# A change to a kernel

A Trainium2 kernel in raw Bass. Each change is traced through the code before it is run; then its result is given, and at the end why.

## The inputs

The reference program's inputs, by name, type and shape:

~~~text
x: float32 [8192, 64]
adj: int32 [8192, 8192]
L0_gnn_entity_embs: float32 [8192, 64]
L0_gnn_W: float32 [64, 64]
L0_gnn_a: float32 [128, 1]
L1_gnn_W: float32 [2, 64, 64]
L1_gnn_lin_w: float32 [2, 128, 32]
L1_gnn_lin_b: float32 [2, 32]
L1_gnn_attn: float32 [2, 32, 1]
L1_gnn_mlp_w: float32 [192, 64]
L1_gnn_mlp_b: float32 [64]
~~~

## The kernel

This version passes the check below. Parts that the changes do not touch are left out, as marked.

~~~python
from contextlib import ExitStack
import concourse.bass as bass
from concourse import mybir
ALU = mybir.AluOpType
ACT = mybir.ActivationFunctionType
F32 = mybir.dt.float32
BF16 = mybir.dt.bfloat16
FP8 = mybir.dt.float8e4
I32 = mybir.dt.int32
U8 = mybir.dt.uint8
U16 = mybir.dt.uint16
ONE8 = 56
AX = mybir.AxisListType.X
P = 128
N = 8192
C = 64
HID = 32
CE = C + 1
NT = N // P
BI = 512
RT = BI // P
NB = N // BI
CW = 1024
UNITS = N // CW * RT
MV = 4
MU = UNITS // MV
MT = NT // MV
NU = NB * UNITS
MR = 6
PRO = UNITS + 14
X_AT = 7
UB_AT = UNITS + 3
AFTER = 20
SS = 4
HB = 32
LV = 16
SPACE = 14
E_LOW = 22
EDGE_FLIP = 0x38383838
LEVELS = float(HB * LV - 2)
NLAYER = 3
ALPHA = 0.2
BIG = 9.0e15
EPS = 1e-5
QUAD = 4
PAIRLAG = 2
DEN = 2 * QUAD
DLAG = 3
ADDED = (0, 1, 2, 3, 4, 5)
ADDLAG = 15
DEN_ORDER = (0, 1, 2, 3, 4, 6, 5, 7)
ADDS = 6
RSTD_AT = 3
LAST_RING = 6
TS = 3 * QUAD
ES = 5
BANKS = (ES, ES + 1, ES)
AHEAD = 3
HALF = 64
ACT_TILES = ((2, 5), (), ())
ON_ACT = tuple(frozenset(j for j in range(AHEAD, NT) if j % 7 in ks) for ks in ACT_TILES)
WC = 2 * C + 2
SEQ_SETUP = 4
SEQ_START = 14
SEQ_HEAD = 12
SEQ_TAIL = (9, 5, 9)
T_EVAC = 4
T_DEN = 5
T_TURN = 8
T_A = 13
T_EXP = 15
T_B = 20
T_C = 23
T_HT = 24
T_HTE = 25
T_OUT = 27
T_OUTE = 28
T_Y = 35
T_D = 40
T_COL = 2
T_COLSUM = 4
T_COLRED = 10
T_COLTURN = 16
T_FSUM = 20
T_XOR = (29, 32, 39, 42)
T_HIST = (33, 36, 40, 43)
T_HCOPY = 45
T_FOLD = 47
T_HEAD = 51
T_HEADT = 56
T_ROWS = 57
T_UA = 63
def units_at(b):
    if b == 0:
        first, count = PRO, 2 * UNITS + AFTER - PRO
    else:
        first, count = (b + 1) * UNITS + AFTER, UNITS
    at = {}
    for k in range(count):
        if first + k < NU:
            at.setdefault(k * NT // count, []).append(first + k)
    return at
def build(nc, x, adj, ent, W0, a0, W12, lin_w, lin_b, attn, mlp_w, mlp_b, out):
    with ExitStack() as ctx:
        def sb(name, shape, dt=F32):
            return ctx.enter_context(nc.sbuf_tensor(name, shape, dt))
        def ps(name, shape, dt=F32):
            return ctx.enter_context(nc.psum_tensor(name, shape, dt))
        def sem(name):
            return ctx.enter_context(nc.semaphore(name))
        nt_d = [nc.dram_tensor(f"nt_d{m}", [NB, P, MT * BI], U8).ap() for m in range(MV)]
        u_d = nc.dram_tensor("u_d", [NLAYER, N], F32).ap()
        xy_d = nc.dram_tensor("xy_d", [2, N, 2 * C], F32).ap()
        def as_probs(a):
            return a.rearrange("p s w -> p (s w)").bitcast(F32).rearrange("p (s w) -> p s w", w=BI)
        nt = sb("nt", [P, 2, MV, MT * BI], U8)
        mi = sb("mi", [P, MR, 2 * CW], U8)
        edges = sb("edges", [P, 2, MT * BI], U8)
        stage = sb("stage", [P, SS, CW], I32)
        feat = sb("feat", [P, 2, NT, CE])
        prob = sb("prob", [P, TS, BI])
        ub = sb("ub", [P, 2, BI])
        cb = sb("cb", [P, 2, BI])
        ua = sb("ua", [P, 2, BI])
        xin = sb("xin", [P, RT, 2 * C])
        acc_s = sb("acc_s", [P, BI])
        halves = sb("halves", [P, CE])
        turnw = sb("turnw", [P, CE])
        diffs = xin[0:C, 3, :]
        g = sb("g", [P, RT, CE])
        z = sb("z", [P, RT, C])
        e = sb("e", [P, RT, C])
        hn = sb("hn", [P, RT, C])
        ht = sb("ht", [CE, BI])
        urow = sb("urow", [RT, P])
# ... lines 136 to 177 left out
        attc = sb("attc", [HID, 2, 2])
        wld = xin[0:C, 0:NLAYER, 0:C]
        ident = sb("ident", [P, P])
        identb = sb("identb", [P, P], BF16)
# ... lines 182 to 198 left out
        s_twe = sem("turning_weights_out")
        s_cs = sem("column_sums_by_strip")
        s_cse = sem("column_sums_out")
        s_ct = sem("column_sums_added")
        s_cr = sem("column_sums_reduced")
        s_colseq = sem("column_sum_steps")
        s_fs1 = sem("feature_sum_by_channel")
        s_fs1e = sem("feature_sum_by_channel_out")
        s_x0 = sem("x_landed")
        s_q0 = sem("a_spread")
        s_w0 = sem("w0row_done")
        s_w0e = sem("w0row_out")
        s_prep = sem("prep_steps")
        s_pt = sem("prep_turned")
        s_pte = sem("prep_turned_out")
        s_one = sem("ones_column_set")
        s_feat0 = sem("entity_features_landed")
        s_ust = sem("u_rows_stored")
        s_fsum = sem("feature_sum_done")
        s_fsume = sem("feature_sum_out")
        s_start = sem("layer_start_done")
        s_stage = [sem(f"adjacency_landed{i}") for i in range(SS)]
        s_mask = sem("mask_unit_made")
        s_turn = [sem(f"mask_turned{i}") for i in range(2 * MV)]
        s_xor = sem("edges_made")
        s_oneh = sem("levels_on_columns")
        s_cols = sem("score_columns_made")
        s_hist = sem("edges_counted")
        s_hse = sem("counts_out")
        s_fold = sem("counts_turned")
        s_mload = [sem(f"mask_loaded{i}") for i in range(2 * MV)]
        s_mst = [sem(f"mask_stored{i}") for i in range(2 * MV)]
        s_ub = [sem("ub_landed0"), sem("ub_landed1")]
        s_xin = sem("xin_landed")
        s_prime = sem("banks_primed")
        s_fill = sem("scores_started_by_dve")
        s_filla = sem("scores_started_by_act")
        s_z = sem("scores_masked")
        s_p = sem("probs_done")
        s_main = sem("probs_used")
        s_den = sem("probs_in_denominators")
        s_two = [sem(f"probs_added_by_two{i}") for i in range(ADDS)]
        s_setup = sem("setup_steps")
        s_startseq = sem("layer_start_steps")
        s_colm = sem("v_bounds_by_partition")
        s_cmt = sem("v_bounds_turned")
        s_dg = sem("v_bounds_on_diagonal")
        s_cms = sem("v_bounds_spread")
        s_headseq = sem("head_steps")
        s_tailseq = [sem(f"tail_steps{l}") for l in range(NLAYER)]
        s_split = sem("maxima_split")
        s_mt = sem("maxima_turned")
        s_mte = sem("maxima_rows_out")
        s_cb = sem("maxima_spread")
        s_cbe = sem("maxima_spread_out")
        s_ua = sem("ua_done")
        s_acce = sem("sums_out")
        s_dene = sem("denominators_out")
        s_gt = sem("sums_turned")
        s_ga = sem("tail_a_done")
        s_ex = sem("tail_exp_done")
        s_mom = sem("variance_done")
        s_rstd = sem("rstd_done")
        s_h = sem("features_done")
        s_htt = sem("features_turned")
        s_hte = sem("features_columns_out")
        s_om = sem("next_products")
        s_oe = sem("next_products_out")
        s_y = sem("output_sums_done")
        s_x1 = sem("x1_stored")
        s_mom2 = sem("last_variance_done")
        s_rstd2 = sem("last_rstd_done")
        s_fin = sem("result_done")
        s_out = sem("result_stored")
        def blk(l, b):
            return l * NB + b
        def tile(l, b, j):
            return (l * NB + b) * NT + j
        def half_block(buf, m, j):
            g, o = divmod(j, 2)
            v = buf.rearrange("p (g i o) -> p g o i", g=MT // 2, o=2)
            return v[:, g, o, :].bitcast(FP8)
        spare = stage[:, :, :].rearrange("p s w -> p (s w)").bitcast(U8).rearrange("p (e w) -> p e w", w=MT * BI)
        def edge_place(l, b, m):
            if l > 0 and b == 0 and m >= 2:
                return spare[:, m - 2, :]
            return edges[:, m % 2, :]
        def landed(l, b, m):
            if l == 0:
                return s_turn[b % 2 * MV + m], 16 * RT * (b // 2 + 1)
            return s_mload[b % 2 * MV + m], 16 * ((l - 1) * (NB // 2) + b // 2 + 1)
        def places(b, j):
            n = (b * NT + j) // QUAD % LAST_RING
            buf = (prob[:, :, :], prob[:, :, :], prob[:, :, :], as_probs(mi[:, 0:QUAD, :]),
                   as_probs(stage[:, :, :]), as_probs(stage[:, :, :]))[n]
            return buf, (0, QUAD, 2 * QUAD, 0, 0, QUAD)[n] + j % QUAD
        def weights(l, b, j):
            if l < 2:
                return prob[:, tile(l, b, j) % TS, :]
            buf, o = places(b, j)
            return buf[:, o, :]
        def added(b, g, h):
            n = 2 * (b * len(ADDED) + ADDED.index(g)) + h
            return s_two[n % ADDS], 16 * (n // ADDS + 1)
        def den_done(b, g):
            return dens(2, b, DEN_ORDER.index(g) + 1)
        def bank(l, j):
            n = j % BANKS[l]
            return den[:, :] if n == ES else eps[:, n, :]
        def freed(l, b, j):
            if j >= BANKS[l]:
                return tile(l, b, j) - BANKS[l] + 1
            k = l if b else l - 1
            last = max(i for i in range(NT) if i % BANKS[k] == j % BANKS[k])
            return tile(l, b, last) - NT + 1
        def den_blocks(l, b):
            return b if l == 0 else (l - 1) * NB + b
        def pairs(l, b, n):
            return (l * NB + b) * (NT // 2) + n
        def dens(l, b, n):
            return den_blocks(l, b) * (NT // DEN) + n
        def started(l, b, j, on_act):
            def some(k, n):
                return sum((i in ON_ACT[k]) == on_act for i in range(n))
            return NB * sum(some(k, NT) for k in range(l)) + b * some(l, NT) + some(l, j + 1)
        def ub_count(l, b, par):
            in_layer = 16 * ((b - par) // 2 + 1)
            return 16 * l * (NB // 2) + in_layer
        def blocks(body):
            for b in range(NB):
                body(b, b % 2, b < NB - 1, b > 0)
# ... lines 330 to 334 left out
        def _(sp):
            n_w = 0
            def w_load(dst, src):
                sp.dma_start(dst, src).then_inc(s_w, 16)
            def adj_load(h):
                b, u = divmod(h, UNITS)
                m, r, c = u // MU, u % MU // 2, u % 2
                if h >= SS:
                    sp.wait_ge(s_mask, h - SS + 1)
                sp.dma_start(stage[:, h % SS, :], adj_v[b, 2 * m + c, r]).then_inc(s_stage[h % SS], 16)
# ... lines 345 to 361 left out
            def ub_load(l, b, par):
                if not (l == 0 and b < 2):
                    sp.wait_ge(s_z, tile(l, b - 1, 0))
                sp.dma_start(ub[:, par, :], u_d[l:l + 1, bass.ds(b * BI, BI)].broadcast_to([P, BI])).then_inc(
                    s_ub[par], 16)
            def xin_load(l, b):
                sp.dma_start(xin[:, :, :], xy_v[l - 1, b]).then_inc(s_xin, 16)
            def xin_free(l, b):
                if b == 0 and l == 2:
                    return
                if l < 2:
                    sp.wait_ge(s_x1, 16 * blk(l, b))
                else:
                    sp.wait_ge(s_mom2, b)
            def turn(h):
                b, u = divmod(h, UNITS)
                par, m, r = b % 2, u // MU, u % MU // 2
                sp.wait_ge(s_mask, h + 1)
                if b >= 2 and r == 0:
                    sp.wait_ge(s_z, tile(0, b - 2, (m + 1) * MT))
                    sp.wait_ge(s_mst[par * MV + m], 16 * (b // 2))
                if (b, m, r) == (1, 0, 0):
                    sp.wait_ge(s_prep, 4)
                dst = nt[:, par, m, :].bitcast(U16).rearrange("p (g i) -> p g i", g=MT // 2)
                sp.dma_start_transpose(dst[:, :, r * P:(r + 1) * P],
                                       mi[:, h // 2 % MR, :].bitcast(U16)).then_inc(s_turn[par * MV + m], 16)
            def unit(h):
                if h + SS < NU:
                    adj_load(h + SS)
                if h % 2 == 1:
                    turn(h)
                if h % MU == 3 and h > MU:
                    store(h // MU - 1)
            def store(n):
                b, m = divmod(n, MV)
                par = b % 2
                sp.wait_ge(s_turn[par * MV + m], 16 * RT * (b // 2 + 1))
                sp.dma_start(nt_d[m][b], nt[:, par, m, :]).then_inc(s_mst[par * MV + m], 16)
            def mask_load(l, b, m):
                if b >= 2:
                    sp.wait_ge(s_z, tile(l, b - 2, (m + 1) * MT))
                sp.dma_start(nt[:, b % 2, m, :], nt_d[m][b]).then_inc(s_mload[b % 2 * MV + m], 16)
# ... lines 404 to 410 left out
            for l in range(NLAYER):
# ... lines 412 to 416 left out
                def body(b, par, head, tail):
# ... lines 418 to 420 left out
                    if l == 0:
                        ub_at = min((t for t in units_at(b) if t >= 10), default=NT)
                        for t, hs_ in sorted(units_at(b).items()):
                            if t == ub_at:
# ... lines 425 to 452 left out
        def _(pool):
# ... lines 454 to 470 left out
            def tail(l, b):
                if l == 0:
                    pool.wait_ge(s_mom, blk(l, b) + 1)
                    nc.gpsimd.tensor_tensor(rstd[:, :], mom2[:, :], half[:, :], ALU.pow).then_inc(s_rstd, 1)
                if l < 2:
                    pool.wait_ge(s_oe, 4 * blk(l, b) + 4)
                    nc.gpsimd.dma_start(u_d[l + 1, bass.ds(b * BI, BI)].rearrange("(r p) -> r p", p=P),
                                        urow[:, :]).then_inc(s_ust, 16)
                    pool.wait_ge(s_y, blk(l, b) + 1)
                    nc.gpsimd.dma_start(xy_v[l, b], xin[:, :, :]).then_inc(s_x1, 16)
            def last_rstd(b):
                pool.wait_ge(s_mom2, b + 1)
                nc.gpsimd.tensor_tensor(rstd[:, :], mom2[:, :], half[:, :], ALU.pow).then_inc(s_rstd2, 1)
            def result(b):
                pool.wait_ge(s_fin, b + 1)
                nc.gpsimd.dma_start(out_v[b], pj[:, :, :]).then_inc(s_out, 16)
            def add_probs(b, g):
                for h in range(2):
                    pool.wait_ge(s_main, pairs(2, b, 4 * g + 2 * h + 2))
                    buf, o = places(b, DEN * g + QUAD * h)
                    nc.gpsimd.dma_start(buf[:, o:o + 2, :], buf[:, o + 2:o + 4, :], accum_op=ALU.add).then_inc(
                        added(b, g, h)[0], 16)
            for l in range(2):
                for b in range(NB):
                    tail(l, b)
            for b in range(NB):
                for g in range(NT // DEN):
                    if g == RSTD_AT and b > 0:
                        last_rstd(b - 1)
                    if g in ADDED:
                        add_probs(b, g)
                    if g == RSTD_AT and b > 0:
                        result(b - 1)
            last_rstd(NB - 1)
            result(NB - 1)
        @block.scalar
        def _(act):
            for l in range(NLAYER):
                act.wait_ge(s_wt, l + 1)
                nc.scalar.activation(wt[:, l, 0:C], misc[0:C, 0:C], ACT.Copy).then_inc(s_wte, 1)
            for l in range(1, NLAYER):
                act.wait_ge(s_wuv, l)
                nc.scalar.activation(wcat[:, l - 1, C:C + 2], misc[0:CE, 0:2], ACT.Copy).then_inc(s_wcat, 1)
            act.wait_ge(s_tw, 1)
            nc.scalar.activation(turnw[:, 0:C], misc[:, 0:C], ACT.Copy).then_inc(s_twe, 1)
            act.wait_ge(s_w0, 1)
            nc.scalar.activation(w0row[:, :, :], misc[:, 0:2 * C].rearrange("p (s c) -> p s c", s=2),
                                 ACT.Copy).then_inc(s_w0e, 1)
            act.wait_ge(s_pt, 1)
            nc.scalar.activation(urow0, misc[0:NT, 0:P], ACT.Copy).then_inc(s_pte, 1)
            def start_scores(l, b, j, par):
                if not (l == 0 and b == 0 and j < ES):
                    act.wait_ge(s_p, freed(l, b, j))
                elif j == min(ON_ACT[l]):
                    act.wait_ge(s_prime, 1)
                if j == min(ON_ACT[l]):
                    act.wait_ge(s_ub[par], ub_count(l, b, par))
                nc.scalar.activation(bank(l, j), ub[:, par, :], ACT.Relu, bias=v8col[:, j:j + 1],
                                     scale=1.0 - ALPHA).then_inc(s_filla, 1)
            def probs(l, b, j):
                if l == 2 and j % DEN == 0:
                    ahead = LAST_RING * QUAD
                    if b == 0 and j == 0:
                        act.wait_ge(s_main, pairs(2, 0, 0))
                    elif b or j >= ahead:
                        c, i = divmod(b * NT + j - ahead, NT)
                        act.wait_ge(s_den, den_done(c, i // DEN))
                if l < 2 and tile(l, b, j) >= TS and j % 2 == 0:
                    old, i = divmod(tile(l, b, j) - TS, NT)
                    ol, ob = divmod(old, NB)
                    if ol == 1:
                        act.wait_ge(s_main, pairs(ol, ob, i // 2 + 1))
                    else:
                        act.wait_ge(s_den, dens(ol, ob, i // DEN + 1))
                act.wait_ge(s_z, tile(l, b, j) + 1)
                nc.scalar.activation(weights(l, b, j), bank(l, j), ACT.Exp,
                                     bias=v2col[:, j:j + 1]).then_inc(s_p, 1)
            def sums_out(l, b, par):
                act.wait_ge(s_main, pairs(l, b, NT // 2))
                nc.scalar.activation(acc_s[:, :], acc[:, :], ACT.Copy).then_inc(s_acce, 1)
            def denominators_out(l, b):
                act.wait_ge(s_den, dens(l, b, NT // DEN))
                nc.scalar.activation(den_s[:, :], den[:, :], ACT.Copy).then_inc(s_dene, 1)
            def tail_exp(l, b):
                act.wait_ge(s_ga, blk(l, b) + 1)
                nc.scalar.activation(e[:, :, :], e[:, :, :], ACT.Exp).then_inc(s_ex, 1)
            def columns_out(l, b):
                act.wait_ge(s_htt, blk(l, b) + 1)
                nc.scalar.activation(ht[0:C, :], misc[0:C, :], ACT.Copy).then_inc(s_hte, 1)
            def products_out(l, b, i):
                act.wait_ge(s_om, 4 * blk(l, b) + i + 1)
                if i < 2:
                    v = misc[:, 0:2 * WC].rearrange("p (r w) -> p r w", w=WC)
                    if l < 2:
                        d = (l + 1) % 2
                        if l == 0:
                            nc.scalar.activation(feat[:, d, bass.ds(b * RT + 2 * i, 2), 0:C - 1],
                                                 hn[:, 2 * i:2 * i + 2, 0:C - 1], ACT.Copy)
                        else:
                            nc.scalar.activation(feat[:, d, bass.ds(b * RT + 2 * i, 2), 0:C], v[:, :, 0:C], ACT.Copy)
                        nc.scalar.activation(vucol[:, d, :, bass.ds(b * RT + 2 * i, 2)].rearrange("p s r -> p r s"),
                                             v[:, :, C:C + 2], ACT.Copy)
                    if i == 0:
                        if l == 2 and not (b == 0):
                            act.wait_ge(s_out, 16 * b)
                        elif not (b == 0 and l == 0):
                            act.wait_ge(s_y, blk(l, b))
                    nc.scalar.activation(pj[:, 2 * i:2 * i + 2, :], v[:, :, C + 2:WC], ACT.Copy).then_inc(
                        s_oe, 3 if l == 2 and i == 1 else 1)
                elif l < 2:
                    act.wait_ge(s_ust, 16 + 16 * blk(l, b))
                    nc.scalar.activation(urow[:, :], misc[0:RT, 0:P], ACT.Copy).then_inc(s_oe, 2)
            def counts_out(l, b):
                act.wait_ge(s_hist, MV * (blk(l, b) + 1))
                nc.scalar.activation(hs[:, :], misc[:, :], ACT.Copy).then_inc(s_hse, 1)
            def maxima_out(l, b, par):
                act.wait_ge(s_mt, blk(l, b) + 1)
                nc.scalar.activation(mrow[0:3, par, :], miscb[0:3, 0:BI], ACT.Copy).then_inc(s_mte, 1)
            def rows_out(l, b, par):
                act.wait_ge(s_cb, blk(l, b) + 1)
                nc.scalar.activation(cb[:, par, :], misc[:, :], ACT.Copy).then_inc(s_cbe, 1)
            def tail_step(l, b, par, t):
                if t == T_EVAC:
                    sums_out(l, b, par)
                if t == T_DEN and l != 1:
                    denominators_out(l, b)
                if t == T_EXP:
                    tail_exp(l, b)
                if t == T_HTE:
                    columns_out(l, b)
                for i in range(3 if l < 2 else 2):
                    if t == T_OUTE + 2 * i:
                        products_out(l, b, i)
            for l in range(NLAYER):
                counts_out(l, 0)
                maxima_out(l, 0, 0)
                rows_out(l, 0, 0)
                def body(b, par, head, tail):
                    for t in range(NT):
                        if t > 0:
                            probs(l, b, t - 1)
                        elif tail:
                            probs(l, b - 1, NT - 1)
                        if t + AHEAD in ON_ACT[l]:
                            start_scores(l, b, t + AHEAD, par)
                        if tail:
                            tail_step(l, b - 1, 1 - par, t)
                        if b == 0 and t == T_COL:
                            act.wait_ge(s_cs, l + 1)
                            nc.scalar.activation(acc_s[:, :], misc[:, :], ACT.Copy).then_inc(s_cse, 1)
                        if b == 0 and l == 1 and t == T_FSUM:
                            act.wait_ge(s_fs1, 1)
                            nc.scalar.activation(acc_s[0:C, 0:P], misc[:, :][0:C, 0:P], ACT.Copy).then_inc(s_fs1e, 1)
                        if b == 0 and l == 1 and t == T_FSUM + 4:
                            act.wait_ge(s_fsum, 1)
                            nc.scalar.activation(fsum[:, :], misc[:, :][:, 0:CE], ACT.Copy).then_inc(s_fsume, 1)
                        if head and t == T_HCOPY:
                            counts_out(l, b + 1)
# ... lines 629 to 637 left out
        def _(pe):
# ... lines 639 to 667 left out
            def wait_started(l, b, j):
                on_act = j in ON_ACT[l]
                pe.wait_ge(s_filla if on_act else s_fill, started(l, b, j, on_act))
            def mask_cols(l, j, head, tail):
                first = j // 2 * 2 - 1
                whole = []
                if tail:
                    whole += [T_TURN, T_HT, T_OUT, T_OUT + 2] + [T_OUT + 4] * (l < 2)
                else:
                    whole += [T_COLSUM] + [T_COLTURN, T_FSUM + 2] * (l == 1)
                if head:
                    whole += [T_FOLD, T_HEADT, T_ROWS]
                return P if any(first <= t < first + 2 for t in whole) else HALF
            def mask_scores(l, b, j, par, cols):
                on_act = j in ON_ACT[l]
# ... lines 683 to 693 left out
            def count_edges(l, b, m):
                n = MV * blk(l, b) + m
                pe.wait_ge(s_xor, n + 1)
                for k in range(MT // 4):
                    for s in range(4):
                        j = 4 * k + s
                        mm = nc.tensor.matmul(misc[s * HB:(s + 1) * HB, :], oneh[:, m * MT + j, :],
                                              half_block(edge_place(l, b, m), m, j), start=(m == 0 and k == 0),
                                              stop=(m == MV - 1 and k == MT // 4 - 1), skip_group_check=True,
                                              tile_position=(0, s * HB))
                mm.then_inc(s_hist, 1)
            def turn_counts(l, b):
                pe.wait_ge(s_hse, blk(l, b) + 1)
                for r in range(RT):
                    mm = nc.tensor.matmul(misc[:, r * HB:(r + 1) * HB], hs[:, r * P:(r + 1) * P], fold[:, :],
                                          start=True, stop=True)
                mm.then_inc(s_fold, 1)
            def column_sums(l):
                for n in range(2):
                    for s in range(4):
                        j = 8 * (4 * n + s)
                        mm = nc.tensor.matmul(misc[:, :][s * 32:(s + 1) * 32, :], ones[:, 0:32],
                                              feat[:, l % 2, j:j + 8, 0:C], start=(n == 0), stop=(n == 1))
                mm.then_inc(s_cs, 1)
            def main(l, b, k):
                for i in range(2):
                    j = 2 * k + i
                    h = C * i
                    pe.wait_ge(s_p, tile(l, b, j) + 1)
                    if j == 0 and not (l == 0 and b == 0):
                        pe.wait_ge(s_acce, blk(l, b))
                    mm = nc.tensor.matmul(acc[h:h + C, :], feat[:, l % 2, j, 0:C], weights(l, b, j),
                                          start=(k == 0), stop=(k == NT // 2 - 1))
                return mm
            def denominators(l, b, k):
                if k == 0 and not (l == 0 and b == 0):
                    pe.wait_ge(s_dene, den_blocks(l, b))
                for i in range(QUAD):
                    mm = nc.tensor.matmul(den[32 * i:32 * i + 32, :], ones[:, 0:32], weights(l, b, QUAD * k + i),
                                          start=(k == 0), stop=(k == NT // QUAD - 1))
                return mm
            def eight_probs(b, g):
                if g == DEN_ORDER[0]:
                    pe.wait_ge(s_dene, den_blocks(2, b))
                if g in ADDED:
                    for h in range(2):
                        pe.wait_ge(*added(b, g, h))
                rounds = ((0, 1, 4, 5),) if g in ADDED else ((0, 1, 2, 3), (4, 5, 6, 7))
                for n, tiles in enumerate(rounds):
                    for i, j in enumerate(tiles):
# ... lines 744 to 747 left out
            def two_quads(l, b, g):
                denominators(l, b, 2 * g)
                denominators(l, b, 2 * g + 1).then_inc(s_den, 1)
            def bounds(l):
                pe.wait_ge(s_colm, l + 1)
                nc.tensor.transpose(misc[0:2, 0:P], cm[:, :], ident[:, :]).then_inc(s_cmt, 1)
                pe.wait_ge(s_dg, l + 1)
                nc.tensor.matmul(misc[:, 0:2], ones[0:2, :], dg[:, :], start=True, stop=True).then_inc(s_cms, 1)
                pe.wait_ge(s_startseq, SEQ_START * l + 2)
# ... lines 757 to 761 left out
            def turn_maxima(l, b):
                pe.wait_ge(s_split, blk(l, b) + 1)
                for r in range(RT):
                    mm = nc.tensor.transpose(miscb[0:3, r * P:(r + 1) * P], parts[:, r, 0:3], identb[:, :])
                mm.then_inc(s_mt, 1)
            def spread_maxima(l, b, par):
                pe.wait_ge(s_mte, blk(l, b) + 1)
                nc.tensor.matmul(misc[:, :], onesb[:, :], mrow[:, par, :], start=True, stop=True).then_inc(s_cb, 1)
            def tail_step(l, b, t):
# ... lines 771 to 784 left out
                if t == T_HT:
                    for r in range(RT):
                        mm = nc.tensor.transpose(misc[0:C, r * P:(r + 1) * P], hn[:, r, :], ident[:, :])
                    mm.then_inc(s_htt, 1)
                for i in range(2):
                    if t == T_OUT + 2 * i:
                        if i == 0:
                            pe.wait_ge(s_hte, blk(l, b) + 1)
                            if not (l == 0 and b == 0):
                                pe.wait_ge(s_oe, 4 * blk(l, b))
                        else:
                            pe.wait_ge(s_oe, 4 * blk(l, b) + 1)
                        for r in range(2):
                            w = C if l == 0 else 0
                            mm = nc.tensor.matmul(misc[:, r * WC + w:(r + 1) * WC],
                                                  ht[:, (2 * i + r) * P:(2 * i + r + 1) * P], wcat[:, l, w:WC],
                                                  start=True, stop=True)
                        mm.then_inc(s_om, 3 if l == 2 and i == 1 else 1)
                if t == T_OUT + 4 and l < 2:
                    pe.wait_ge(s_oe, 4 * blk(l, b) + 2)
                    nc.tensor.transpose(misc[0:RT, 0:P], vucol[:, (l + 1) % 2, 1, bass.ds(b * RT, RT)],
                                        ident[:, :]).then_inc(s_om, 2)
            for l in range(NLAYER):
                if l == 0:
                    pe.wait_ge(s_feat0, 16)
                else:
                    pe.wait_ge(s_oe, 4 * blk(l, 0))
                    bounds(l)
# ... lines 813 to 818 left out
                def body(b, par, head, tail):
                    for t in range(NT):
# ... lines 821 to 824 left out
                        if t % 2 == 1:
# ... lines 826 to 828 left out
                            elif tail:
                                main(l, b - 1, NT // 2 + k).then_inc(s_main, 1)
                        for g in DEN_ORDER if l == 2 else ():
                            at = DEN * (g + 1) + (ADDLAG if g in ADDED else DLAG)
                            if t == at:
                                eight_probs(b, g)
# ... lines 835 to 859 left out
                        if head and t == T_HIST[0]:
                            if tail:
                                pe.wait_ge(s_oe, 4 * blk(l, b))
                            else:
                                pe.wait_ge(s_fsume, l + 1)
                        for m in range(MV if head else 0):
                            if t == T_HIST[m]:
                                count_edges(l, b + 1, m)
# ... lines 868 to 876 left out
                if l == 0:
                    two_quads(l, NB - 1, NT // DEN - 1)
                for g in DEN_ORDER if l == 2 else ():
                    if DEN * (g + 1) + (ADDLAG if g in ADDED else DLAG) >= NT:
                        eight_probs(NB - 1, g)
                for t in range(NT):
# ... lines 883 to 886 left out
        def _(dve):
            dv = nc.vector
            def step(ins, seq, n):
                ins.then_inc(seq, 1)
                dve.wait_ge(seq, n)
            def make_mask(h):
                b, u = divmod(h, UNITS)
                n, c = h // MU, u % 2
                dve.wait_ge(s_stage[h % SS], 16 * (h // SS + 1))
                if u % MU == 0 and n >= 2:
                    s, count = landed(0, (n - 2) // MV, (n - 2) % MV)
                    dve.wait_ge(s, count)
                out = mi[:, h // 2 % MR, c * CW:(c + 1) * CW].rearrange("q (g p o) -> q g o p", p=P, o=2)
                src = stage[:, h % SS, :].rearrange("q (g o p) -> q g o p", p=P, o=2)
                dv.tensor_scalar(out, src, 0, ONE8, ALU.is_le, ALU.mult).then_inc(s_mask, 1)
            for h in range(SS):
                make_mask(h)
            dve.wait_ge(s_w, 16 * 14)
            for l in range(2):
                for s in range(2):
                    dv.tensor_tensor_reduce(out=acc_s[0:C, (2 * l + s) * HID:(2 * l + s + 1) * HID], in0=lin[:, l, s, :], in1=att[:, l, :], scale=1.0,
                                            scalar=0.0, op0=ALU.mult, op1=ALU.add,
                                            accum_out=q[:, l + 1, 1 - s:2 - s]).then_inc(s_setup, 1)
            dve.wait_ge(s_zero, 15)
            dve.wait_ge(s_const, 6)
            for h in range(2):
                ins = dv.tensor_scalar(diffs[:, h * C:(h + 1) * C], ident[0:C, 0:C], ident[0:C, C - 1:C], None,
                                       ALU.subtract)
            ins.then_inc(s_sp, 1)
            dv.tensor_tensor(turnw[:, C:CE], ident[:, C - 1:C], ident[:, P - 1:P], ALU.add).then_inc(s_sp, 1)
            for s in range(2):
                ins = dv.tensor_scalar(q0[:, s, :], ones[0:C, :], q[:, 0, s:s + 1], None, ALU.mult)
            ins.then_inc(s_q0, 1)
            def make_edges(l, b, m):
                n = MV * blk(l, b) + m
                s, count = landed(l, b, m)
                dve.wait_ge(s, count)
                if l > 0 and b == 0 and m >= 2:
                    dve.wait_ge(s_mask, NU)
                elif n >= 2:
                    dve.wait_ge(s_hist, n - 1)
                dv.tensor_scalar(edge_place(l, b, m).bitcast(I32), nt[:, b % 2, m, :].bitcast(I32), EDGE_FLIP, None,
                                 ALU.bitwise_xor).then_inc(s_xor, 1)
            def head(l, b, par, part):
                at = blk(l, b) * SEQ_HEAD
                if part == 0:
                    row_maxima(l, b, par, at)
                if part == 1:
                    split_first(l, b, at)
                if part == 2:
                    split_rest(at)
            def row_maxima(l, b, par, at):
                dve.wait_ge(s_fold, blk(l, b) + 1)
                u = vucol[:, l % 2, 1, bass.ds(b * RT, RT)]
                counts = misc[:, 0:RT * HB].bitcast(I32).rearrange("p (r k) -> p r k", k=HB)
                base = kstep[:, :].rearrange("p (o k) -> p o k", o=1).broadcast_to([P, RT, HB])
                step(dv.tensor_scalar(he[:, :, :], counts, 23, None, ALU.logical_shift_right), s_headseq, at + 1)
                step(dv.scalar_tensor_tensor(hx[:, :, :], he[:, :, :], 0, base, ALU.is_gt, ALU.mult), s_headseq, at + 2)
                step(dv.tensor_tensor(hx[:, :, :], hx[:, :, :], he[:, :, :], ALU.add), s_headseq, at + 3)
                step(dv.tensor_reduce(kmax[:, :], hx[:, :, :], AX, ALU.max), s_headseq, at + 4)
                dv.tensor_scalar(emp[:, par, :], kmax[:, :], 0.5, None, ALU.is_le)
                step(dv.tensor_scalar(vm[:, :], kmax[:, :], gst[:, 5:6], gst[:, 7:8], ALU.mult, ALU.add),
                     s_headseq, at + 5)
                step(dv.scalar_tensor_tensor(ns[:, :], vm[:, :], gst[:, 6:7], u, ALU.max, ALU.add),
                     s_headseq, at + 6)
                step(dv.scalar_tensor_tensor(nm[:, :], ns[:, :], ALPHA, ns[:, :], ALU.mult, ALU.max),
                     s_headseq, at + 7)
                step(dv.scalar_tensor_tensor(nm[:, :], u, ALPHA, nm[:, :], ALU.mult, ALU.subtract),
                     s_headseq, at + 8)
            def split_first(l, b, at):
                if not (l == 0 and b == 0):
                    dve.wait_ge(s_mt, blk(l, b))
                step(dv.tensor_copy(parts[:, :, 0], nm[:, :]), s_headseq, at + 9)
                step(dv.tensor_tensor(r1[:, :], nm[:, :], parts[:, :, 0], ALU.subtract), s_headseq, at + 10)
            def split_rest(at):
                step(dv.tensor_copy(parts[:, :, 1], r1[:, :]), s_headseq, at + 11)
                step(dv.tensor_tensor(nm[:, :], r1[:, :], parts[:, :, 1], ALU.subtract), s_headseq, at + 12)
                dv.tensor_copy(parts[:, :, 2], nm[:, :]).then_inc(s_split, 1)
            def spread(a):
                return a.rearrange("p (r o) -> p r o", o=1).broadcast_to([P, RT, C])
            def row_sums_to_means(src, seq, at):
                step(dv.tensor_reduce(mom[:, :], src, AX, ALU.add), seq, at + 1)
                dv.tensor_scalar(mom[:, :], mom[:, :], 1.0 / C, None, ALU.mult).then_inc(seq, 1)
            def variances(src):
                for r in range(RT):
                    ins = dv.tensor_tensor_reduce(out=z[:, r, :], in0=src[:, r, :], in1=src[:, r, :], scale=1.0 / C,
                                                  scalar=EPS, op0=ALU.mult, op1=ALU.add, accum_out=mom2[:, r:r + 1])
                return ins
            def tail_aggregate(l, b, par):
                seq, at = s_tailseq[l], b * SEQ_TAIL[l]
                dve.wait_ge(s_gt, blk(l, b) + 1)
                dve.wait_ge(s_fsume, l + 1)
                for r in range(RT):
                    ins = dv.scalar_tensor_tensor(g[:, r, :], fsum[:, :], emp[:, par, r:r + 1],
                                                  misc[:, r * CE:(r + 1) * CE], ALU.mult, ALU.add)
                step(ins, seq, at + 1)
                dv.reciprocal(rden[:, :], g[:, :, C]).then_inc(seq, 1)
            def x_rows(b):
                return feat[:, 1, b * RT:(b + 1) * RT, 0:C]
            def tail_elu(l, b):
                seq, at = s_tailseq[l], b * SEQ_TAIL[l]
                dve.wait_ge(seq, at + 2)
                step(dv.tensor_tensor(z[:, :, :], g[:, :, 0:C], spread(rden[:, :]), ALU.mult), seq, at + 3)
                if l == 0:
                    step(dv.tensor_tensor(z[:, :, :], z[:, :, :], x_rows(b), ALU.add), seq, at + 4)
                else:
                    dve.wait_ge(s_xin, 16 * (blk(l, b) - NB + 1))
                if not (l == 0 and b == 0):
                    dve.wait_ge(s_htt, blk(l, b))
                dv.tensor_scalar(hn[:, :, :], z[:, :, :], 0.0, -1.0, ALU.max, ALU.add)
                dv.tensor_scalar(e[:, :, :], z[:, :, :], 0.0, None, ALU.min).then_inc(s_ga, 1)
            def tail_features(l, b):
                seq, at = s_tailseq[l], b * SEQ_TAIL[l] + (4 if l == 0 else 3)
                dve.wait_ge(s_ex, blk(l, b) + 1)
                step(dv.tensor_tensor(hn[:, :, :], hn[:, :, :], e[:, :, :], ALU.add), seq, at + 1)
                if l == 0:
                    step(dv.tensor_tensor(hn[:, :, :], hn[:, :, :], x_rows(b), ALU.add), seq, at + 2)
                    row_sums_to_means(hn[:, :, :], seq, at + 2)
                else:
                    step(dv.tensor_scalar(z[:, :, :], xin[:, :, 0:C], ALPHA, None, ALU.mult), seq, at + 2)
                    dv.scalar_tensor_tensor(hn[:, :, :], hn[:, :, :], 1.0 - ALPHA, z[:, :, :], ALU.mult,
                                            ALU.add).then_inc(s_h, 1)
            def tail_centre(b):
                dve.wait_ge(s_tailseq[0], b * SEQ_TAIL[0] + 8)
                step(dv.tensor_tensor(hn[:, :, :], hn[:, :, :], spread(mom[:, :]), ALU.subtract), s_tailseq[0],
                     b * SEQ_TAIL[0] + 9)
                variances(hn).then_inc(s_mom, 1)
            def tail_norm(b):
                dve.wait_ge(s_rstd, b + 1)
                dv.tensor_tensor(hn[:, :, :], hn[:, :, :], spread(rstd[:, :]), ALU.mult).then_inc(s_h, 1)
            def tail_output(l, b):
                dve.wait_ge(s_oe, 4 * blk(l, b) + 2)
                yb = xin[:, :, C:2 * C]
                if l == 0:
                    dve.wait_ge(s_h, blk(l, b) + 1)
                    if b > 0:
                        dve.wait_ge(s_x1, 16 * b)
                    dv.tensor_copy(xin[:, :, 0:C], hn[:, :, :])
                    dv.tensor_tensor(yb, hn[:, :, :], pj[:, :, :], ALU.add).then_inc(s_y, 1)
                elif l == 1:
                    dv.tensor_tensor(yb, yb, pj[:, :, :], ALU.add).then_inc(s_y, 1)
                else:
                    seq, at = s_tailseq[l], b * SEQ_TAIL[l] + 5
                    step(dv.tensor_tensor(pj[:, :, :], yb, pj[:, :, :], ALU.add), seq, at + 1)
                    row_sums_to_means(pj[:, :, :], seq, at + 1)
                    dve.wait_ge(seq, at + 3)
                    step(dv.tensor_tensor(pj[:, :, :], pj[:, :, :], spread(mom[:, :]), ALU.subtract), seq, at + 4)
                    variances(pj).then_inc(s_mom2, 1)
            def tail_result(b):
                dve.wait_ge(s_rstd2, b + 1)
                dv.tensor_tensor(pj[:, :, :], pj[:, :, :], spread(rstd[:, :]), ALU.mult).then_inc(s_fin, 1)
            def column_sums(l):
                dve.wait_ge(s_ct, l + 1)
                step(dv.tensor_reduce(fsum[:, 0:C], misc[:, :].rearrange("p (t c) -> p c t", c=C), AX, ALU.add),
                     s_colseq, l + 1)
                dv.memset(fsum[:, C:CE], float(N))
                dv.tensor_scalar(fsum[:, 0:C], fsum[:, 0:C], 1.0 / 32, None, ALU.mult).then_inc(
                    s_cr if l == 1 else s_fsume, 1)
            def tail_step(l, b, par, t):
                if t == T_A:
                    tail_aggregate(l, b, par)
                if t == T_A + 1:
                    tail_elu(l, b)
                if t == T_B:
                    tail_features(l, b)
                if t == T_B + 1 and l == 0:
                    tail_centre(b)
                if t == T_C and l == 0:
                    tail_norm(b)
                if t == T_Y:
                    tail_output(l, b)
                if t == T_D and l == 2:
                    tail_result(b)
            def start_scores(l, b, j, par):
                if not (l == 0 and b == 0 and j < ES):
                    dve.wait_ge(s_p, freed(l, b, j))
                    if (l, b, j) == (1, 0, ES):
                        dve.wait_ge(s_dene, NB)
                elif j == 0:
                    dve.wait_ge(s_prime, 1)
                dv.scalar_tensor_tensor(bank(l, j), ua[:, par, :], v8col[:, j:j + 1], cb[:, par, :],
                                        ALU.add, ALU.max).then_inc(s_fill, 1)
            def add_u(l, b, par):
                dve.wait_ge(s_cbe, blk(l, b) + 1)
                dve.wait_ge(s_ub[par], ub_count(l, b, par))
                dv.scalar_tensor_tensor(ua[:, par, :], ub[:, par, :], 1.0 - ALPHA, cb[:, par, :], ALU.mult,
                                        ALU.add).then_inc(s_ua, 1)
            node_scratch = nt[:, 1, 0:2, :].rearrange("p m w -> p (m w)").bitcast(F32).rearrange(
                "p (t c) -> p t c", c=C)
            def node_products(s):
                w = w0row[:, s, :].rearrange("p (o c) -> p o c", o=1).broadcast_to([P, NT, C])
                step(dv.tensor_tensor(node_scratch, feat[:, s, :, 0:C], w, ALU.mult), s_prep, 2 * s + 1)
            def node_sums(s):
                step(dv.tensor_reduce(vucol[:, 0, s, :], node_scratch, AX, ALU.add), s_prep, 2 * s + 2)
            def bounds(l):
                at = SEQ_START * l
                v = vucol[:, l % 2, 0, :]
                dv.tensor_reduce(cm[:, 0:1], v, AX, ALU.max)
                dv.tensor_reduce(cm[:, 1:2], v, AX, ALU.min, negate=True).then_inc(s_colm, 1)
                dve.wait_ge(s_cmt, l + 1)
                step(dv.tensor_reduce(cr[:, :], misc[0:2, 0:P], AX, ALU.max), s_startseq, at + 1)
                dv.tensor_scalar(dg[:, :], ident[0:2, 0:2], cr[:, :], None, ALU.mult).then_inc(s_dg, 1)
                dve.wait_ge(s_cms, l + 1)
                step(dv.tensor_copy(gst[:, 0:2], misc[:, 0:2]), s_startseq, at + 2)
                step(dv.tensor_tensor(gst[:, 2:3], gst[:, 0:1], gst[:, 1:2], ALU.add), s_startseq, at + 3)
                step(dv.tensor_scalar(gst[:, 2:3], gst[:, 2:3], 1.001, 1e-30, ALU.mult, ALU.add), s_startseq, at + 4)
                step(dv.reciprocal(gst[:, 3:4], gst[:, 2:3]), s_startseq, at + 5)
                dv.tensor_scalar(gst[:, 6:7], gst[:, 1:2], -1.0, None, ALU.mult)
                dv.tensor_scalar(gst[:, 5:6], gst[:, 2:3], 1.0 / (LEVELS * SPACE), None, ALU.mult)
                step(dv.tensor_scalar(gst[:, 4:5], gst[:, 3:4], LEVELS, None, ALU.mult), s_startseq, at + 6)
                step(dv.scalar_tensor_tensor(gst[:, 7:8], gst[:, 5:6], -1.0 * (E_LOW - SPACE), gst[:, 6:7], ALU.mult,
                                             ALU.add), s_startseq, at + 7)
            def levels(l):
                at = SEQ_START * l
                v = vucol[:, l % 2, 0, :]
                def over(a, pat):
                    return a.rearrange(pat, o=1).broadcast_to([P, MT, HB])
                step(dv.tensor_scalar(ni[:, :], v, gst[:, 6:7], gst[:, 4:5], ALU.subtract, ALU.mult),
                     s_startseq, at + 8)
                dv.tensor_scalar(kk[:, :], ni[:, :], 4, None, ALU.arith_shift_right)
                step(dv.tensor_scalar(ww[:, :], ni[:, :], LV - 1, None, ALU.bitwise_and), s_startseq, at + 9)
                step(dv.tensor_scalar(ww[:, :], ww[:, :], SPACE, E_LOW, ALU.mult, ALU.add), s_startseq, at + 10)
                dv.tensor_scalar(ww[:, :], ww[:, :], 23, None, ALU.logical_shift_left)
                for m in range(MV):
                    q = slice(m * MT, (m + 1) * MT)
# ... lines 1112 to 1114 left out
                    dv.tensor_tensor(oneh[:, q, :], oneh[:, q, :], over(ww[:, q].bitcast(F32), "p (t o) -> p t o"),
                                     ALU.mult).then_inc(s_oneh, 1)
                dv.tensor_scalar(v8col[:, :], v, 1.0 - ALPHA, None, ALU.mult)
                dv.tensor_scalar(v2col[:, :], v, ALPHA, None, ALU.mult).then_inc(s_cols, 1)
                dve.wait_ge(s_cols, l + 1)
            def masks(first, end):
                for h in range(first, end):
                    make_mask(h)
            for l in range(NLAYER):
                if l == 0:
                    dve.wait_ge(s_const, 6)
                    dv.tensor_reduce(fold[:, :], ident[:, :].rearrange("p (s k) -> p k s", k=HB), AX, ALU.add)
                    dv.tensor_scalar(kstep[:, :], iota[:, :], LV * SPACE, None, ALU.mult)
                    masks(SS, 8)
                    dve.wait_ge(s_w0e, 1)
# ... lines 1130 to 1155 left out
                    add_u(0, 0, 0)
                else:
                    dve.wait_ge(s_oe, 4 * blk(l, 0))
                    if l == 1:
# ... lines 1160 to 1193 left out
_INS = ["x", "adj", "L0_gnn_entity_embs", "L0_gnn_W", "L0_gnn_a", "L1_gnn_W", "L1_gnn_lin_w", "L1_gnn_lin_b",
        "L1_gnn_attn", "L1_gnn_mlp_w", "L1_gnn_mlp_b"]
def kernel(**inputs):
# ... lines 1197 to 1202 left out
    for name in _INS:
        a = _np.ascontiguousarray(inputs[name])
        arrays[f"in_{name}_dram"] = a
        args.append(nc.dram_tensor(f"in_{name}_dram", a.shape, _mybir.dt.from_np(a.dtype), kind="ExternalInput").ap())
    args.append(nc.dram_tensor("out_0_dram", (N, C), F32, kind="ExternalOutput").ap())
# ... lines 1208 to 1211 left out
~~~

## The check

Each version is built for the chip and then run in the instruction-level simulator with its race detector on. The run must end, and the outputs must be finite and agree with the reference within bounds. A version can fail by a data race, a semaphore race, a deadlock, NaN or inf, wrong values, a read of memory that it has not written, or a refusal by the build. The simulator fills memory that was never written with NaN and refuses most reads of bytes that still belong to an earlier tile.

## Change 1, to the kernel above

~~~diff
--- before.py
+++ after.py
@@ -63,7 +63,7 @@
 SEQ_SETUP = 4
 SEQ_START = 14
 SEQ_HEAD = 12
-SEQ_TAIL = (9, 5, 9)
+SEQ_TAIL = (9, 4, 8)
 T_EVAC = 4
 T_DEN = 5
 T_TURN = 8
@@ -256,6 +256,8 @@
         s_dene = sem("denominators_out")
         s_gt = sem("sums_turned")
         s_ga = sem("tail_a_done")
+        s_neg = sem("negative_parts_made")
+        s_x0a = sem("rows_scaled")
         s_ex = sem("tail_exp_done")
         s_mom = sem("variance_done")
         s_rstd = sem("rstd_done")
@@ -553,7 +555,13 @@
                 nc.scalar.activation(den_s[:, :], den[:, :], ACT.Copy).then_inc(s_dene, 1)
             def tail_exp(l, b):
                 act.wait_ge(s_ga, blk(l, b) + 1)
-                nc.scalar.activation(e[:, :, :], e[:, :, :], ACT.Exp).then_inc(s_ex, 1)
+                if l == 0:
+                    nc.scalar.activation(e[:, :, :], e[:, :, :], ACT.Exp).then_inc(s_ex, 1)
+                    return
+                nc.scalar.activation(e[:, :, :], z[:, :, :], ACT.Relu, scale=-1.0).then_inc(s_neg, 1)
+                act.wait_ge(s_neg, blk(l, b) - NB + 1)
+                nc.scalar.activation(e[:, :, :], e[:, :, :], ACT.Exp, scale=-1.0).then_inc(s_ex, 1)
+                nc.scalar.activation(z[:, :, :], xin[:, :, 0:C], ACT.Copy, scale=ALPHA).then_inc(s_x0a, 1)
             def columns_out(l, b):
                 act.wait_ge(s_htt, blk(l, b) + 1)
                 nc.scalar.activation(ht[0:C, :], misc[0:C, :], ACT.Copy).then_inc(s_hte, 1)
@@ -993,8 +1001,11 @@
                     dve.wait_ge(s_xin, 16 * (blk(l, b) - NB + 1))
                 if not (l == 0 and b == 0):
                     dve.wait_ge(s_htt, blk(l, b))
-                dv.tensor_scalar(hn[:, :, :], z[:, :, :], 0.0, -1.0, ALU.max, ALU.add)
-                dv.tensor_scalar(e[:, :, :], z[:, :, :], 0.0, None, ALU.min).then_inc(s_ga, 1)
+                if l == 0:
+                    dv.tensor_scalar(e[:, :, :], z[:, :, :], 0.0, None, ALU.min).then_inc(s_ga, 1)
+                    dv.tensor_scalar(hn[:, :, :], z[:, :, :], 0.0, -1.0, ALU.max, ALU.add)
+                else:
+                    dv.tensor_scalar(hn[:, :, :], z[:, :, :], 0.0, -1.0, ALU.max, ALU.add).then_inc(s_ga, 1)
             def tail_features(l, b):
                 seq, at = s_tailseq[l], b * SEQ_TAIL[l] + (4 if l == 0 else 3)
                 dve.wait_ge(s_ex, blk(l, b) + 1)
@@ -1003,7 +1014,7 @@
                     step(dv.tensor_tensor(hn[:, :, :], hn[:, :, :], x_rows(b), ALU.add), seq, at + 2)
                     row_sums_to_means(hn[:, :, :], seq, at + 2)
                 else:
-                    step(dv.tensor_scalar(z[:, :, :], xin[:, :, 0:C], ALPHA, None, ALU.mult), seq, at + 2)
+                    dve.wait_ge(s_x0a, blk(l, b) - NB + 1)
                     dv.scalar_tensor_tensor(hn[:, :, :], hn[:, :, :], 1.0 - ALPHA, z[:, :, :], ALU.mult,
                                             ALU.add).then_inc(s_h, 1)
             def tail_centre(b):
@@ -1026,7 +1037,7 @@
                 elif l == 1:
                     dv.tensor_tensor(yb, yb, pj[:, :, :], ALU.add).then_inc(s_y, 1)
                 else:
-                    seq, at = s_tailseq[l], b * SEQ_TAIL[l] + 5
+                    seq, at = s_tailseq[l], b * SEQ_TAIL[l] + 4
                     step(dv.tensor_tensor(pj[:, :, :], yb, pj[:, :, :], ALU.add), seq, at + 1)
                     row_sums_to_means(pj[:, :, :], seq, at + 1)
                     dve.wait_ge(seq, at + 3)
~~~

### Trace

1. The hunks, in order.
- `SEQ_TAIL` goes from (9, 5, 9) to (9, 4, 8): counts on `s_tailseq[1]` and `s_tailseq[2]`.
- Two new semaphores, `s_neg` and `s_x0a`.
- `tail_exp` on ScalarE: layer 0 is unchanged. Layers 1 and 2 run Relu(-z) into `e`, then Exp(-e) in `e`, then a Copy of `xin[:, :, 0:C]` times ALPHA into `z`.
- `tail_elu` on VectorE: layer 0 now writes `e` first with `s_ga`, then `hn` with no increment. Layers 1 and 2 write only `hn`, with `s_ga`.
- `tail_features`: the VectorE multiply into `z` becomes a wait on `s_x0a`.
- `tail_output`, layer 2: the sequence offset goes from 5 to 4.

2. Does the step count still add up? Layer 1 has `tail_aggregate` +1 and +2, `tail_elu` +3, and `tail_features` with `at = b*4+3`, step +1, so 4 per block. That matches 4. Layer 2 adds `tail_output` with `at = b*8+4`: step +1, `row_sums_to_means` gives +2 and +3, and the last step gives +4, so 8. For b=0 the values are 1..8, for b=7 57..64, for b=15 121..128. Layer 0 still has 9. The counts agree.

3. Are the new semaphores met at the right values? `blk(l, b) - NB + 1` with NB=16 gives 1 at (1,0), 16 at (1,15), 17 at (2,0) and 32 at (2,15). Each of those tails increments `s_neg` once and `s_x0a` once, because layer 0 returns early. Each semaphore has one producer, ScalarE, and no clear is printed. Those waits close.

4. Values in layers 1 and 2: Relu(-z) is -min(z,0), and Exp with scale -1 gives exp(min(z,0)). `hn` holds max(z,0)-1, so the sum is the ELU. `z` becomes ALPHA times x, as the removed multiply made it. Scale is a plain constant, and the operands are fp32 SBUF tensors on 128 partitions, legal for ScalarE.

5. Is `z` ready for the ScalarE Relu? `step(dv.tensor_tensor(z...), seq, at + 3)` waits for its own completion before the `hn` operation that carries `s_ga`. Yes. May ScalarE then overwrite `z`? VectorE's only pending reader is that `hn` operation, whose completion is `s_ga`. ScalarE's own Relu read is complete once `act.wait_ge(s_neg, ...)` passes. That closes both. The Relu result in `e` is also covered by the `s_neg` wait before Exp reads it.

6. Has `xin` landed when ScalarE reads it? ScalarE has no wait on `s_xin`, but VectorE executes `dve.wait_ge(s_xin, 16 * (blk(l, b) - NB + 1))` before the operation that increments `s_ga`. ScalarE waits on that. At (1,0) the count is 16. The next load into `xin` waits on `s_x1` or `s_mom2`, both downstream of `tail_output`, which follows VectorE's wait on `s_x0a`. The VectorE write in layer 1's `tail_output` touches only columns C to 2C. Closed.

7. Does VectorE's final combination see both inputs? `hn + e` is stepped at +1, then `dve.wait_ge(s_x0a, ...)` covers `z`. Layer 2's `variances(pj)` uses `z` as scratch only after that wait. No open access in this path.

8. Layer 0 after the swap: who orders the `hn` write before the `hn` read? The code is now
`dv.tensor_scalar(e...).then_inc(s_ga, 1)`
`dv.tensor_scalar(hn..., 0.0, -1.0, ALU.max, ALU.add)`
and in `tail_features`
`dve.wait_ge(s_ex, blk(l, b) + 1)`
`step(dv.tensor_tensor(hn, hn, e, ALU.add), ...)`.
Before the change, `hn` was issued ahead of the operation carrying `s_ga`, so `s_ga`, then Exp, then `s_ex` covered it. Now `s_ga` fires at the end of the `e` operation. ScalarE can run Exp and raise `s_ex` without anything depending on `hn`. The `hn` write increments no semaphore at all.

9. Could engine order alone suffice? The Trainium skill's page on VectorE states that its pipeline DRAIN does not make a same-engine read after write safe, and that a semaphore or one intervening operation removes the stale read it measured. The printed code follows the same discipline: `tail_elu` waits for the reciprocal's own count one step later, and `tail_output` waits for VectorE's own `s_h`. A detector that goes by semaphores needs an edge here.

10. Could other VectorE waits between T_A+1 = 14 and T_B = 20 supply one? In a block with scores running, `start_scores` waits on `freed = tile - 5 + 1`. `ON_ACT[0]` takes j = 16, 19 and 23. VectorE starts tile j at t=j, so its start at t=20 is j=20, which waits for tile 15's Exp. Tile 15 is started at t=15. If that start follows `tail_elu`, its `s_fill` covers `hn` and the chain closes. If j=20 is started only after `tail_features`, the last earlier start is j=18, which waits for tile 13's Exp, too early to help. VectorE's `body` is left out, so that order stays unknown. Masks come every second t, and a mask at h needs `s_mask >= h - 3`, a mask eight steps earlier, so they do not help.

11. Is there a tail without that ambiguity? `blocks` passes `tail = b > 0`, and the body handles block b-1. Block 15 of layer 0 is therefore never a tail inside the body. It belongs after the block loop, where PE has its own `for t in range(NT):`. With no tiles started there, the wait chain of step 10 has no source: layer 1's scores need features that this tail produces. Between `tail_elu` and `tail_features`, `tail_step` has no operation at t = 15..19. The `hn` write and the `hn` read are then neighbours with only the `s_ex` wait between them. The VectorE drain lines are left out, but none of the printed helpers gives an edge.

12. Other effects of the swap: Exp in place on `e` runs beside an operation that reads `z` and writes `hn`, so those are disjoint. `hn` is still written after `dve.wait_ge(s_htt, ...)`. The later layer 0 steps are unchanged.

13. Weighing: counts, values, and the layer 1 and 2 handoffs close. The open item is layer 0's `hn`, written without an increment after `s_ga` and read after a wait that only follows `e`. It is present at block 15 whatever the body order, and perhaps earlier. The forecast is a data race on `hn`, the remaining doubt being how strictly two accesses on one engine are judged.

Verdict before the run: it fails with a data race (chance of passing: 14 in 100).

### Result

The version failed with a data race.

~~~text
RaceCondition: Single-core race (core 0)
READ(hn) without proper synchronization with prior op WRITE(hn) which is DVE instruction #2005, but this READ is only synchronized with DVE instructions through #2004.
Prior Instruction I-38079 : DVE TensorScalarPtr out=[dt.float32@hn_set:[[256, 128], [1, 256]]] in=[dt.float32@z_set:[[256, 128], [1, 256]], 0, -1] op0=AluOpType.max reverse0=False op1=AluOpType.add reverse1=False apply_transpose=False is_tensor_scalar_addr=False is_scalar_tensor_tensor=False is_tensor_tensor_scan=False negate_second_output=False 
Current Instruction I-38081 : DVE TensorTensor wait:S[tail_exp_done]>=16 out=[dt.float32@hn_set:[[256, 128], [1, 256]]] in=[dt.float32@hn_set:[[256, 128], [1, 256]], dt.float32@e_set:[[256, 128], [1, 256]]] op=AluOpType.add  update:S[tail_steps0]++1
  Fil
~~~

## Trying a fix

Steps 8 and 11 found this. Write I-38079 is DVE #2005, layer 0's unsignalled max/add into `hn`; reader I-38081 waits only for `tail_exp_done` >= 16, block 15, reaching #2004. The repair gives that write its own count, awaited before the read, and keeps `e` first.

~~~diff
--- before.py
+++ after.py
@@ -259,4 +259,5 @@
         s_neg = sem("negative_parts_made")
         s_x0a = sem("rows_scaled")
+        s_pos = sem("positive_parts_made")
         s_ex = sem("tail_exp_done")
         s_mom = sem("variance_done")
@@ -1004,9 +1005,11 @@
                 if l == 0:
                     dv.tensor_scalar(e[:, :, :], z[:, :, :], 0.0, None, ALU.min).then_inc(s_ga, 1)
-                    dv.tensor_scalar(hn[:, :, :], z[:, :, :], 0.0, -1.0, ALU.max, ALU.add)
+                    dv.tensor_scalar(hn[:, :, :], z[:, :, :], 0.0, -1.0, ALU.max, ALU.add).then_inc(s_pos, 1)
                 else:
                     dv.tensor_scalar(hn[:, :, :], z[:, :, :], 0.0, -1.0, ALU.max, ALU.add).then_inc(s_ga, 1)
             def tail_features(l, b):
                 seq, at = s_tailseq[l], b * SEQ_TAIL[l] + (4 if l == 0 else 3)
+                if l == 0:
+                    dve.wait_ge(s_pos, b + 1)
                 dve.wait_ge(s_ex, blk(l, b) + 1)
                 step(dv.tensor_tensor(hn[:, :, :], hn[:, :, :], e[:, :, :], ALU.add), seq, at + 1)
~~~

`s_pos` rises once per layer 0 block, so the wait for b + 1, up to 16, covers exactly the `hn` write and its read of `z`. The write precedes the wait on the same engine, so no deadlock follows. `SEQ_TAIL` stays untouched. One more semaphore should fit. The remaining risk is a second fault in the new ScalarE work of layers 1 and 2, whose handoffs close in steps 3 to 7. Chance of passing: 90 in 100.

The patched version passed the check.

The pass confirms that a count on layer 0's `hn` write, awaited before the read, closes the race. It cures the fault and keeps `e` first, so Exp may still overlap `hn`; the cost is one semaphore and one wait. A step on `s_tailseq[0]`, with later counts raised, could serve instead. The forecast leans on step 6, yet `xin_free` returns unwaited for `b == 0 and l == 2`. The patched version was not run on a chip.

## Why change 1 failed

The deciding rule is the one behind the message: of two VectorE instructions, the reader must be synchronized with the writer's instruction, by its own or an earlier wait or an explicit drain. The Trainium skill agrees that VectorE's DRAIN does not make a same-engine read after write safe. Before the change, `hn` was issued ahead of the operation that raises `s_ga`, so the chain through `s_ex` covered it.

Harm on a chip is unclear: the read waits out a ScalarE Exp of 256 elements per partition, which probably outlasts the write, but nothing guarantees it.

The trace in hindsight. Steps 8 and 11 decided it. Step 6 is not shown by the printed lines in "The next load into `xin` waits on `s_x1` or `s_mom2`": `xin_free` returns without a wait for `b == 0 and l == 2`, so for that load the ordering rests on left-out lines; the patched version has the same code there. Steps 10 and 11 leaned on left-out VectorE lines, the order in `body` and the drain after the last block. The failing result settles step 13's doubt whether two accesses on one engine are judged. The report names block 15, the last of layer 0: in the earlier blocks other waits ordered the pair.

To carry over. When two neighbouring VectorE operations swap places and one carries the semaphore, check that every later reader's wait still covers the one now issued after the increment. Try first the block where no other work supplies extra waits.
